# A change to a kernel

A Trainium2 kernel in raw Bass. Each change is traced through the code before it is run; then its result is given, and at the end why.

## The inputs

From the reference program:

~~~python
kernel_name = 'mk_metaformer_d2_conv_nhwc1024_r4_0cff22'
~~~

The reference program's inputs, by name, type and shape:

~~~text
x: float32 [4, 24, 16, 256]
L0_conv_W_qkv: float32 [256, 768]
L0_conv_W_proj: float32 [256, 256]
L0_conv_b_proj: float32 [256]
L0_ffn_gate_w: float32 [256, 8]
L0_ffn_gate_b: float32 [8]
L0_ffn_w1: float32 [8, 256, 1024]
L0_ffn_b1: float32 [8, 1024]
L0_ffn_w2: float32 [8, 1024, 256]
L0_ffn_b2: float32 [8, 256]
L1_conv_W_qkv: float32 [256, 768]
L1_conv_W_proj: float32 [256, 256]
L1_conv_b_proj: float32 [256]
L1_ffn_router_w: float32 [256, 8]
L1_ffn_W1: float32 [8, 256, 1344]
L1_ffn_b1: float32 [8, 1344]
L1_ffn_W2: float32 [8, 672, 256]
L1_ffn_b2: float32 [8, 256]
~~~

## The kernel

This version passes the check below. Parts that the changes do not touch are left out, as marked.

~~~python
from contextlib import ExitStack
import concourse.bass as bass
from concourse import mybir
F32 = mybir.dt.float32
F32R = mybir.dt.float32r
BF16 = mybir.dt.bfloat16
F16 = mybir.dt.float16
I32 = mybir.dt.int32
ALU = mybir.AluOpType
ACT = mybir.ActivationFunctionType
AX = mybir.AxisListType
P = 128
B, N, PIX, C = 4, 24, 16, 256
BN = B * N
TOKENS = B * N * PIX
TILES = TOKENS // P
KC = C // P
HEADS, HD = 16, 16
HPH = P // HD
GROUP = 4
HGROUPS = HEADS // GROUP
NPT = P // PIX
E, TOPK = 8, 2
# ... lines 24 to 28 left out
TAB = MAX_BLOCKS + MAX_BLOCKS % 2
ROW_CHUNKS = 4
# ... lines 31 to 36 stand in the diff
V_BANKS = (6, 7, 4)
FOLD_MM, FOLD = 3, 7
PIECES = 4
# ... lines 40 to 51 left out
STACK_LOW, STACK_BIAS_LOW, STACK_ROWS = 64, 96, 98
# ... lines 53 to 56 left out
class LayerSems:
    def __init__(self, sem, L):
        self.conv_in = sem(f"conv_in_{L}")
        self.route_in = sem(f"route_in_{L}")
        self.var = sem(f"var_{L}")
        self.std = sem(f"std_{L}")
        self.rstd = sem(f"rstd_{L}")
# ... lines 64 to 80 left out
        self.o_act = sem(f"o_act_{L}")
# ... lines 82 to 85 left out
        self.xn2 = sem(f"xn2_{L}")
        self.lg = sem(f"lg_{L}")
        self.top2 = sem(f"top2_{L}")
# ... lines 89 to 91 left out
        self.hot_rows = sem(f"hot_rows_{L}")
        self.hot_blk = sem(f"hot_blk_{L}")
# ... lines 94 to 99 stand in the diff
        self.gcol = sem(f"gcol_{L}")
        self.scol = sem(f"scol_{L}")
# ... lines 102 to 123 left out
def metaformer(nc, x, conv_w, ffn_w, out):
    with ExitStack() as ctx:
        def sb(name, shape, dt=F32):
            return ctx.enter_context(nc.sbuf_tensor(name, shape, dt))
        def sem(name):
            return ctx.enter_context(nc.semaphore(name))
        banks = ctx.enter_context(nc.psum_tensor("banks", [P, 8, 512], F32))
        bank = [banks[:, i, :] for i in range(8)]
# ... lines 132 to 134 left out
        with nc.sbuf_tensor("seed_rows", [P, SEED_ROWS * SEED_WIDE], F32) as seed_rows:
            pass
        xres_all = sb("xres", [P, TILES, C + E])
        region_d = sb("region_d", [P, SEED_ROWS * SEED_WIDE - TILES * (C + E)])
        xres = xres_all[:, :, 0:C]
        x_logits = xres_all[:, :, C:C + E]
        with nc.sbuf_tensor("region_a", [P, 4096], F32) as region_a:
            pass
        with nc.sbuf_tensor("onehot_blk", [P, GROUPS, 4, TAB, 2], BF16) as onehot_blk:
# ... lines 144 to 151 left out
        with nc.sbuf_tensor("region_b", [P, KC * TOKENS], F32) as region_b:
# ... lines 153 to 155 left out
        wqkv = sb("wqkv", [P, KC, 3 * C + E])
        wproj = sb("wproj", [P, KC, C + E])
# ... lines 158 to 167 left out
        outT = region_b[:, :].rearrange("p (k n q) -> p k n q", k=KC, q=PIX)
# ... lines 169 to 176 left out
        table_out = sb("table_out", [P, 5])
        std = sb("std", [P, TILES])
        eps_col = sb("eps_col", [P, 2])
        rstd = sb("rstd", [P, TILES])
        less_mean = sb("less_mean", [P, TILES])
        xn2 = raw[:, 1, 0:TILES * C].rearrange("p (i c) -> p i c", i=TILES)
        logits = sb("logits", [P, TILES, E])
        all_ones = sb("all_ones", [P, P])
        b_col = sb("b_col", [P, KC])
        b_route = sb("b_route", [P, KC, E])
        b_logit = sb("b_logit", [P, E])
        wprojT = sb("wprojT", [P, KC, C])
# ... lines 189 to 228 left out
        ident = sb("ident", [P, P])
# ... lines 230 to 249 left out
        lay = [LayerSems(sem, L) for L in range(2)]
# ... lines 251 to 253 left out
        fold_mm = sem("fold_mm")
        fold = sem("fold")
# ... lines 256 to 262 left out
        dve_chain = sem("dve_chain")
        rows_go = sem("rows_go")
        swept = sem("swept")
        seed_dma = sem("seed_dma")
# ... lines 267 to 273 stand in the diff
            eng.wait_ge(s.xn, min(tiles, ACT_TILES))
            if tiles > ACT_TILES:
# ... lines 276 to 348 left out
        def _(sp):
# ... lines 350 to 365 left out
            def load_seed(L, e):
# ... lines 367 to 369 left out
                if not FFN[L].tail:
                    sp.dma_start(row[:, wide:wide + C], ffn_w[L][5][e].partition_broadcast(P)).then_inc(seed_dma, 16)
                    seeds[0] += 1
            def seed_loaded():
                sp.wait_ge(seed_dma, 16 * seeds[0])
                sp.sem_inc(seed_in, 1)
            def load_expert(L, e, half):
# ... lines 377 to 389 left out
                for part, (to, src, end) in enumerate(parts):
                    pieces = -(-end // (WORDS[L] // PIECES))
                    if e >= SLOTS + 2:
                        sp.wait_ge(lay[L].w_lo, PIECES * (e - 2) + pieces)
                        if pieces == -(-f.wide // (WORDS[L] // PIECES)):
                            load_seed(L, e - 1)
                    elif 1 <= e <= SLOTS:
                        sp.wait_ge(lay[L].pool_split, PIECES * (e - 1) + pieces)
                    done = part_in[part] if e < SLOTS else raw_dma[half]
                    sp.dma_start(to, src).then_inc(done, 16)
                    if part == PIECES - 1:
                        for to, src in stacked:
                            sp.dma_start(to, src).then_inc(done, 16)
# ... lines 403 to 406 left out
            def expert_loaded(L, half):
                sp.wait_ge(raw_dma[half], 16 * loads[half])
                sp.sem_inc(lay[L].raw_ready, 1)
# ... lines 410 to 414 left out
            for L in range(2):
                s = lay[L]
# ... lines 417 to 420 left out
                dst = (mid_dram, out_rows)[L].rearrange("(i p) c -> p i c", p=P)
# ... lines 422 to 430 stand in the diff
                sp.wait_ge(s.gathered, 16)
# ... lines 432 to 437 left out
                if L == 0:
                    load_conv(1)
                    sp.wait_ge(s.lg, 1)
# ... lines 441 to 444 left out
                sp.wait_ge(s.w_lo, PIECES * (E - 2) + 1)
                load_seed(L, E - 1)
                seed_loaded()
                if L == 0:
                    sp.wait_ge(s.w_lo, PIECES * E)
                    load_expert(1, 0, 0)
                    sp.wait_ge(s.tab, 2)
                    blocks = block_count(sp)
                    sp.wait_ge(s.gated, blocks)
                    sp.wait_ge(s.added, 16 * (blocks - 2))
                    sp.sem_inc(s.moe_done, 1)
                    load_x(1, mid_dram)
            sp.wait_ge(lay[1].tab, 2)
            sp.wait_ge(lay[1].added, 16 * block_count(sp))
            sp.sem_inc(lay[1].moe_done, 1)
        @block.gpsimd
        def _(pool):
# ... lines 462 to 508 left out
            for L in range(2):
                s = lay[L]
                w = WORDS[L] // PIECES
                for q in range(PIECES * SLOTS):
# ... lines 513 to 516 left out
                    if L == 1 and q == 0:
                        pool.wait_ge(last_hot, 4)
                        pool.wait_ge(lay[0].moe_done, 1)
# ... lines 520 to 524 left out
                                                w_hi[stack[0], e, stack[1]].bitcast(F32), ALU.subtract))
                    pool.tensor_tensor(w_lo[:, e, at], raw[:, 0, at], w_hi[:, e, at].bitcast(F32), ALU.subtract
# ... lines 527 to 533 stand in the diff
                        pool.wait_ge(s.xT_mm, b - 1)
                        pool.wait_ge(s.gathered, 16 * (b - 1))
# ... lines 536 to 542 left out
                def scatter(b, rows, n):
# ... lines 544 to 549 left out
                    pool.indirect_dma_start(out=acc, out_offset=bass.IndirectOffsetOnAxis(ap=scol[:, n:n + 1], axis=0),
                                            in_=rows, in_offset=None, bounds_check=TOKENS - 1,
# ... lines 552 to 557 stand in the diff
                        scatter(b - 1, y_half(1 - half), 1 - half)
                pool.wait_ge(s.tab, 2)
# ... lines 560 to 579 left out
        def _(act):
            def high_pieces(L, p, end):
                s, f = lay[L], FFN[L]
                w = WORDS[L] // PIECES
                for q in range(p, end):
# ... lines 585 to 587 left out
                    nc.scalar.copy(w_hi[:, q // PIECES, at], raw[:, 0, at]).then_inc(s.first_hi, 1)
            for L in range(2):
                s, f = lay[L], FFN[L]
                def first_high(p, end):
                    high_pieces(L, p, end)
                def deviations(g, second):
                    act.wait_ge(s.var, TILES * second + 4 * (g + 1))
                    nc.scalar.activation(std[:, 4 * g:4 * g + 4], mean_var[:, 4 * g:4 * g + 4, 1], ACT.Sqrt,
                                         bias=eps_col[:, second:second + 1]).then_inc(s.std, 1)
                def normalise(tiles):
                    act.wait_ge(s.rstd, tiles.start // 4 + 1)
                    for i in tiles:
                        nc.scalar.activation(xn[:, i, :], xres[:, i, :], ACT.Identity,
                                             bias=less_mean[:, i:i + 1], scale=rstd[:, i:i + 1]).then_inc(s.xn, 1)
# ... lines 602 to 617 left out
                normalise(range(ahead, 8))
                for j in range(2, 6):
# ... lines 620 to 626 stand in the diff
                def exponentials(g):
                    act.wait_ge(s.sub, g + 1)
                    for h in range(GROUP * g, GROUP * (g + 1)):
                        o = (h - GROUP * g) * BN
                        exps = nc.scalar.activation(probs[:, h, :], bank[g][0:BN, o:o + BN], ACT.Exp,
                                                    bias=less_max[:, h:h + 1], accum_out=row_sum[:, h:h + 1])
                    exps.then_inc(s.expd, 1)
                def attn_out(g):
                    act.wait_ge(s.aT_mm, g + 1)
                    nc.scalar.copy(attnT[:, GROUP * g:GROUP * g + GROUP, :],
                                   bank[g][0:BN, 0:GROUP * BN].rearrange("p (h n) -> p h n", h=GROUP)
                                   ).then_inc(s.aT, 1)
                if L == 0:
                    first_high(0, 1)
                values_out(0)
                first_high(*((1, 2), (4, 5))[L])
                values_out(1)
                first_high(*((2, 3), (5, 6))[L])
                values_out(2)
                first_high(*((3, 4), (6, 7))[L])
# ... lines 647 to 649 left out
                first_high(*((4, 5), (7, 8))[L])
                exponentials(2)
# ... lines 652 to 661 stand in the diff
                values_out(7)
# ... lines 663 to 669 stand in the diff
                        act.wait_ge(s.aT_mm, HGROUPS)
                    nc.scalar.copy(o_sb[:, :, 2 * HD * j:2 * HD * (j + 1)].rearrange("p q (h d) -> p h q d", h=2),
# ... lines 672 to 696 stand in the diff
                nc.scalar.activation(small[:, 0, :], small[:, 0, :], ACT.Exp).then_inc(s.exp8, 1)
                act.wait_ge(s.tab, 2)
                if f.tail:
                    nc.scalar.copy(bank[5][STACK_BIAS_LOW:P, 3 * P:4 * P], one_rows[STACK_BIAS_LOW:P, :]
                                   ).then_inc(s.bias_hot, 1)
                def xT_high(b):
# ... lines 703 to 705 left out
                    nc.scalar.copy(xT_hi[:, :, :], bank[7][:, 0:C].rearrange("p (k s) -> p k s", k=KC)
# ... lines 707 to 716 left out
                def split(q, b):
                    act.wait_ge(s.e_mm, b - 1)
                    act.wait_ge(s.raw_ready, q // PIECES + 1)
                    for rows, at in piece_parts(L, q, 0):
                        copy = nc.scalar.copy(w_hi[rows, (q // PIECES) % SLOTS, at], raw[rows, (q // PIECES) % 2, at])
                    copy.then_inc(s.w_hi, 1)
# ... lines 723 to 766 left out
                xT_high(0)
                block_loop(act, step, 1, s.tab)
# ... lines 769 to 774 stand in the diff
            nc.vector.memset(all_ones[:, :], 1.0).then_inc(busy_ready, 1)
            for n in range(2):
                nc.vector.memset(eps_col[:, n:n + 1], LN_EPS[n])
            nchain, nstat = [0], [0]
            for L in range(2):
                s, f = lay[L], FFN[L]
                def chain(ins):
                    nchain[0] += 1
                    ins.then_inc(dve_chain, 1)
                    dve.wait_ge(dve_chain, nchain[0])
                def sums_of(tiles):
                    for i in tiles:
                        nc.vector.bn_stats(stats[:, i, :], xres[:, i, :]).then_inc(stat, 1)
                    nstat[0] += len(tiles)
                def stats_of(tiles):
                    dve.wait_ge(stat, nstat[0])
                    for i in tiles:
                        nc.vector.bn_aggr(mean_var[:, i, :], stats[:, i, :]).then_inc(s.var, 1)
                def reciprocals(g, second):
                    dve.wait_ge(s.std, 3 * second + g + 1)
                    tiles = slice(4 * g, 4 * g + 4)
                    chain(nc.vector.reciprocal(rstd[:, tiles], std[:, tiles]))
                    if 3 * second + g < 5:
                        less_means(g)
                def less_means(g):
                    tiles = slice(4 * g, 4 * g + 4)
                    nc.vector.scalar_tensor_tensor(out=less_mean[:, tiles], in0=mean_var[:, tiles, 0], scalar=-1.0,
                                                   in1=rstd[:, tiles], op0=ALU.mult, op1=ALU.mult).then_inc(s.rstd, 1)
                def normalise(i, dst, done):
                    nc.vector.tensor_scalar(dst[:, i, :], xres[:, i, :], mean_var[:, i, 0:1], rstd[:, i:i + 1],
                                            ALU.subtract, ALU.mult).then_inc(done, 1)
                def centre():
                    dve.wait_ge(fold_mm, FOLD_MM * L + 1)
                    dve.wait_ge(s.route_in, 48 if L == 0 else 32)
                    centred = wqkv[:, :, 3 * C:3 * C + E]
# ... lines 810 to 819 stand in the diff
                    dve.wait_ge(lay[0].xn2, TILES)
                    dve.wait_ge(lay[0].moe_done, 1)
                def x_here(j):
# ... lines 823 to 830 left out
                    sums_of(range(2 * j, 2 * j + 2))
                for g in range(3):
# ... lines 833 to 836 left out
                    stats_of(range(4 * g, 4 * g + 4))
                    if L == 0 and g == 0:
                        reciprocals(0, 0)
                if L == 0:
                    centre()
                reciprocals(2, 0)
                dve.wait_ge(s.rstd, 3)
# ... lines 844 to 847 left out
                for j in range(6):
                    dve.wait_ge(s.xnT, j + 1)
# ... lines 850 to 855 stand in the diff
                for k in range(KC):
                    nc.vector.tensor_tensor(qmask[:, HPH * k:HPH * (k + 1), :],
                                            qk[:, 0, k, :].unsqueeze(1).to_broadcast([P, HPH, BN]),
                                            q_mask[:, :].unsqueeze(2).to_broadcast([P, HPH, BN]),
                                            ALU.mult).then_inc(s.qm, 1)
# ... lines 861 to 867 left out
                def sm_back(g):
                    dve.wait_ge(s.expd, g + 1)
                    chain(nc.vector.reciprocal(row_sum[:, heads(g)], row_sum[:, heads(g)]))
                    nc.vector.tensor_tensor(probs[:, heads(g), :], probs[:, heads(g), :],
                                            row_sum[:, heads(g)].unsqueeze(2).to_broadcast([BN, GROUP, BN]),
                                            ALU.mult).then_inc(s.attn, 1)
                dve.wait_ge(s.conv_in, 48)
                wait_xn(dve, s, TILES)
# ... lines 876 to 891 stand in the diff
                    tiles = slice(4 * g, 4 * g + 4)
                    nc.vector.tensor_tensor(xres[:, tiles, :], xres[:, tiles, :],
                                            bproj[:, :].unsqueeze(1).to_broadcast([P, 4, C]), ALU.add).then_inc(s.b_added, 1)
                for j in range(1, 8, 2):
                    dve.wait_ge(s.av_mm, j + 1)
                    if j == 1:
                        dve.wait_ge(s.aT_mm, HGROUPS)
                    nc.vector.tensor_copy(o_sb[:, :, 2 * HD * j:2 * HD * (j + 1)].rearrange("p q (h d) -> p h q d", h=2),
                                          bank[j % 4][0:BN, :].rearrange("p (h q d) -> p h q d", h=2, q=PIX)
# ... lines 901 to 908 stand in the diff
                dve.wait_ge(s.av_mm, 8)
# ... lines 910 to 915 left out
                dve.wait_ge(fold, FOLD * (L + 1))
                chain(nc.vector.tensor_tensor(x_logits, x_logits, tiles_bc(std[:, :]), ALU.mult))
                nc.vector.tensor_tensor(x_logits, x_logits, experts_bc(b_logit[:, :]), ALU.add).then_inc(x_part, 1)
                dve.wait_ge(x_part, L + 1)
                def add_projected(j):
                    dve.wait_ge(s.y_mm, j + 1)
                    pair = slice(2 * (j % 4), 2 * (j % 4) + 2)
# ... lines 923 to 932 stand in the diff
                                                           0.0, ALU.mult, ALU.add))
                        first = nc.vector.scalar_tensor_tensor(out=pick[:, k, :, :], in0=nth[:, :, :], scalar=1.0,
                                                               in1=cand[:, :, :], op0=ALU.is_equal, op1=ALU.mult)
                        if k == 0:
                            chain(first)
                            chain(nc.vector.scalar_tensor_tensor(out=lg2[:, :, :], in0=pick[:, 0, :, :], scalar=NEG,
                                                                 in1=cur, op0=ALU.mult, op1=ALU.add))
                            cur = lg2[:, :, :]
                    first.then_inc(s.top2, 1)
# ... lines 942 to 949 stand in the diff
                    if j in (2, 4):
                        reciprocals(j // 2 - 1, 1)
                if L == 0:
                    reciprocals(2, 1)
                    dve.wait_ge(s.rstd, 5)
                    dve.wait_ge(const_done, 2)
                    chain(nc.vector.tensor_tensor(logits[:, :, :], x_logits, tiles_bc(rstd[:, :]), ALU.mult))
                    nc.vector.tensor_tensor(logits[:, :, :], logits[:, :, :], experts_bc(broute[:, :]), ALU.add
                                            ).then_inc(s.lg, 1)
                    less_means(2)
                    dve.wait_ge(s.lg, 1)
                    top_two(logits[:, :, :])
                    chain(nc.vector.tensor_tensor(prob8[:, :, :], logits[:, :, :], tiles_bc(m_top[:, 0, :]),
# ... lines 963 to 971 stand in the diff
                total = bank[4][:, E * TILES:2 * E * TILES].rearrange("p (e i) -> p e i", e=E)
                flat = "p e i -> p (e i)"
                chain(nc.vector.tensor_tensor_scan(incl[:, :, :].rearrange(flat), scan_keep[:, :, :].rearrange(flat),
                                                   total.rearrange(flat), 0.0, ALU.mult, ALU.add))
# ... lines 976 to 978 left out
                chain(nc.vector.tensor_tensor_scan(first_slot[:, :], scan_keep[:, 0, 1:2 + E], slots_of[:, :], 0.0,
                                                   ALU.mult, ALU.add))
                chain(nc.vector.tensor_tensor(slot_of[:, :, :].rearrange("p i e -> p e i"), place[:, :, :],
                                              first_slot[:, 0:E].unsqueeze(2).to_broadcast([P, E, TILES]), ALU.add))
                chain(nc.vector.tensor_tensor(term[:, :, :, :], slot_of[:, :, :].unsqueeze(1)
                                              .to_broadcast([P, TOPK, TILES, E]), pick[:, :, :, :], ALU.mult))
# ... lines 985 to 992 left out
                nc.vector.tensor_tensor(token_blk, blk_hot[:, :, :, :],
                                        pairs_bc(token_id[:, :, :].rearrange("p k i -> p (k i)"), TAB), ALU.mult
# ... lines 995 to 997 left out
                for c in range(ROW_CHUNKS):
                    groups = slice(c * step_groups, (c + 1) * step_groups)
                    nc.vector.tensor_tensor(onehot_row[:, groups, :, :],
                                            less_iota[:, :, :].unsqueeze(1).to_broadcast([P, step_groups, P, 2]),
# ... lines 1002 to 1010 stand in the diff
                                        ).then_inc(s.tab, 1)
                nc.vector.tensor_scalar(id_sb[:, 0, :], bank[5][:, 0:TAB], -1.0, None, ALU.add)
                chain(nc.vector.tensor_scalar(endblk[:, :], first_slot[:, 1:1 + E], 1.0 / P, None, ALU.mult))
# ... lines 1014 to 1046 left out
                def gate_bias(b):
# ... lines 1048 to 1051 left out
                    nc.vector.tensor_scalar(gated_bias[:, :], seed_row(L, e % SEED_ROWS)[:, f.wide:f.wide + C],
                                            col(gate_tab, b), None, ALU.mult).then_inc(s.gated, 1)
# ... lines 1054 to 1090 left out
                def step(b, ahead=True, last=False, left=0):
# ... lines 1092 to 1126 left out
                    if after(b, 1):
# ... lines 1128 to 1134 left out
                        if f.tail:
                            nc.vector.tensor_scalar(rows, bank[6][:, 0:C], col(gate_tab, b - 1), None,
                                                    ALU.mult).then_inc(s.e_sb, 1)
                        else:
                            nc.vector.scalar_tensor_tensor(out=rows, in0=bank[6][:, 0:C],
                                                           scalar=col(gate_tab, b - 1), in1=gated_bias[:, :],
                                                           op0=ALU.mult, op1=ALU.add).then_inc(s.e_sb, 1)
# ... lines 1142 to 1146 left out
        @block.tensor
        def _(pe):
# ... lines 1149 to 1156 left out
            def column_sums(route_in, there):
                pe.wait_ge(route_in, there)
# ... lines 1159 to 1164 stand in the diff
            pe.wait_ge(busy_ready, 2)
            for L in range(2):
                s, f = lay[L], FFN[L]
                for j in range(6):
                    wait_xn(pe, s, 2 * j + 2)
                    for i in range(2):
                        for k in range(KC):
                            mm = pe.transpose(bank[XT_BANKS[j]][:, (2 * i + k) * P:(2 * i + k + 1) * P],
                                              xn[:, 2 * j + i, k * P:(k + 1) * P], ident[:, :])
                    mm.then_inc(s.xnT_mm, 1)
# ... lines 1175 to 1178 left out
                def values(j):
                    for q in (2 * j, 2 * j + 1):
# ... lines 1181 to 1184 left out
                        for k in range(KC):
                            of_pixel = xnT[:, k, :].rearrange("p (n q) -> p q n", q=PIX)[:, q, :]
                            mm = pe.matmul(bank[V_BANKS[q % 3]][0:BN, 0:C + E], of_pixel,
                                           wqkv[:, k, 2 * C:3 * C + E], start=(k == 0), stop=(k == KC - 1))
                        mm.then_inc(s.v_mm, 1)
                def scores(g):
# ... lines 1191 to 1193 left out
                    for h in range(GROUP * g, GROUP * (g + 1)):
                        o = (h - GROUP * g) * BN
                        mm = pe.matmul(bank[g][0:BN, o:o + BN], qmask[:, h, :], kT[:, h // HPH, :],
                                       start=False, stop=(h % GROUP == GROUP - 1))
                    mm.then_inc(s.s_mm, 1)
                def attn_transpose(g):
                    pe.wait_ge(s.attn, g + 1)
                    for h in range(GROUP * g, GROUP * (g + 1)):
                        o = (h - GROUP * g) * BN
                        mm = pe.transpose(bank[g][0:BN, o:o + BN], probs[:, h, :], ident[0:BN, 0:BN])
# ... lines 1204 to 1210 stand in the diff
                    for m in range(KC):
                        for k in range(KC):
                            o = (KC * v + m) * BN
                            mm = pe.matmul(bank[5][:, o:o + BN], wqkv[:, k, v * C + m * P:v * C + (m + 1) * P],
                                           xm[:, :, k, :], start=(k == 0), stop=(k == KC - 1))
                mm.then_inc(s.qk_mm, 1)
# ... lines 1217 to 1219 left out
                scores(0)
                scores(1)
# ... lines 1222 to 1243 stand in the diff
                attn_transpose(2)
                attn_transpose(3)
                values(7)
                pe.wait_ge(s.v, PIX)
                for j in range(8):
                    pe.wait_ge(s.aT, min(j + 1, HGROUPS))
                    if j >= 4:
                        pe.wait_ge((s.o_act, s.o_dve)[j % 2], (j - 4) // 2 + 1)
                    for h in (2 * j, 2 * j + 1):
                        o = (h - 2 * j) * C
                        mm = pe.matmul(bank[j % 4][0:BN, o:o + C], attnT[:, h, :], v_sb[:, :, h * HD:(h + 1) * HD],
                                       start=True, stop=True)
                    mm.then_inc(s.av_mm, 1)
                for j in range(8):
                    k, q0 = j // 4, 4 * (j % 4)
                    if j % 4 == 0:
                        pe.wait_ge(s.o_act, 2 * (k + 1))
                        pe.wait_ge(s.o_dve, 2 * (k + 1))
                    if j >= 4:
                        pe.wait_ge((s.o_act, s.o_dve)[j % 2], 4 + (j - 4) // 2 + 1)
                    for q in range(4):
                        mm = pe.transpose(bank[4 + j % 4][:, q * BN:(q + 1) * BN], o_sb[:, q0 + q, k * P:(k + 1) * P],
                                          ident[0:BN, 0:BN])
                    mm.then_inc(s.oT_mm, 1)
                pe.wait_ge(s.o_act, 8)
                pe.wait_ge(s.o_dve, 8)
                pe.wait_ge(fold, FOLD * L + 6)
                for j in range(6):
                    if j >= 4:
                        pe.wait_ge(s.attn, HGROUPS + j - 3)
                    for i in range(2):
                        n = NPT * (2 * j + i)
                        for k in range(KC):
                            mm = pe.matmul(bank[2 * (j % 4) + i][:, 0:C + E], outT[:, k, n:n + NPT, :], wproj[:, k, :],
                                           start=(k == 0), stop=(k == KC - 1))
                    mm.then_inc(s.y_mm, 1)
                pe.wait_ge(s.attn, HGROUPS + 4)
                keep_busy(BUSY_TOP, 7)
                pe.wait_ge(s.top2, 1)
                if L == 0:
                    pe.wait_ge(const_done, 2)
                for n, m in ((0, after_or_at), (1, ones)):
                    for k in range(TOPK):
                        mm = pe.matmul(bank[4][:, n * E * TILES:(n + 1) * E * TILES], m[:, :],
                                       pick[:, k, :, :].rearrange("p i e -> p e i"), start=(k == 0), stop=(k == TOPK - 1))
                    mm.then_inc(s.cnt_mm, 1)
                keep_busy(BUSY_LIST, 0)
                pe.wait_ge(s.hot_blk, 1)
                for j in range(PAIRS):
                    if j % (PAIRS // ROW_CHUNKS) == 0:
                        pe.wait_ge(s.hot_rows, j // (PAIRS // ROW_CHUNKS) + 1)
                    mm = pe.matmul(bank[5][:, 0:TAB], of_pair(onehot_row, j), of_pair(token_blk, j),
# ... lines 1296 to 1303 left out
                def x_transpose(b, half):
# ... lines 1305 to 1310 left out
                    for k in range(KC):
                        mm = pe.transpose(bank[7][:, k * P:(k + 1) * P], rows[:, k * P:(k + 1) * P], ident[:, :])
# ... lines 1313 to 1316 left out
                def first_product(b, e):
# ... lines 1318 to 1321 left out
                    for n, c in enumerate(order):
# ... lines 1323 to 1325 left out
                        for k in range(KC):
                            mm = product(bank[c][:, 0:f.chunk], xT_hi[:, k, :], xT_lo[:, k, :], high[:, k, cs],
                                         low[:, k, cs], False, k == KC - 1, onto=True)
                        mm.then_inc(s.h_mm, 1)
                def h_transpose(b):
                    for j in range(2):
# ... lines 1332 to 1334 left out
                        for k in range(f.tiles[j].start, f.tiles[j].stop):
# ... lines 1336 to 1340 left out
                            mm = pe.transpose(bank[4 + j][0:rows, o:o + P], tile, ident[:, :])
                        mm.then_inc(s.hT_mm, 1)
                def second_product(b, e):
# ... lines 1344 to 1347 left out
                    for k in range(f.full):
# ... lines 1349 to 1351 left out
                        mm = product(bank[6][:, 0:C], hT_hi[:, k, :], hT_lo[:, k, :], high[:, k, :], low[:, k, :],
                                     k == 0, k == f.kt - 1)
                    if f.tail:
                        mm = pe.matmul(bank[6][:, 0:C], hT_hi[0:STACK_ROWS, f.full, :], high[0:STACK_ROWS, f.full, :],
# ... lines 1356 to 1371 left out
                for j in range(PAIRS):
                    mm = pe.matmul(bank[6][:, 0:3 * TAB], of_pair(onehot_row, j), onehot_blk[:, j // 2, 1:4, :, j % 2],
                                   start=(j == 0), stop=(j == PAIRS - 1))
                mm.then_inc(s.tab_mm, 1)
# ... lines 1376 to 1387 left out
                def last_rows(j, n):
                    for i in range(2):
                        mm = pe.matmul(bank[XT_BANKS[j]][:, i * C:(i + 1) * C], last_hots[n][:, 2 * j + i, :], last_y[n],
# ... lines 1391 to 1402 left out
                if L == 0:
                    for j in range(*EARLY_PAIRS):
                        last_rows(j, 0)
                    column_sums(lay[1].route_in, 32)
                    pe.wait_ge(last_hot, 4)
                    pe.wait_ge(s.e_sb, blocks)
                    for j in range(6):
# ... lines 1410 to 1415 stand in the diff
        'L1_ffn_router_w', 'L1_ffn_W1', 'L1_ffn_b1', 'L1_ffn_W2', 'L1_ffn_b2']
# ... lines 1417 to 1434 left out
~~~

## The check

Each version is built for the chip and then run in the instruction-level simulator with its race detector on. The run must end, and the outputs must be finite and agree with the reference within bounds. A version can fail by a data race, a semaphore race, a deadlock, NaN or inf, wrong values, a read of memory that it has not written, or a refusal by the build. The simulator fills memory that was never written with NaN and refuses most reads of bytes that still belong to an earlier tile. The race detector takes semaphore waits and drains, with what follows from them, as order. Queue order serves between TensorE's matmuls and transposes, except in the row-tile case below; on another engine it does not order a compute instruction's write after an earlier compute instruction's read, whatever the distance. It also counts as data races, when nothing orders them, two engines on one PSUM bank and 32-partition quadrant, reads included; two matmuls from different row tiles of one tiling mode into one bank and quadrant; and two Pool instructions in which different Q7 cores both read or both write the same 16 partitions, the cores being counted from each operand's start partition. A wait on an engine's compute instruction covers its earlier compute instructions. Most reads of SBUF or PSUM bytes last written under another tensor's name are refused, padding included.

## Change 1, to the kernel above

~~~diff
--- before.py
+++ after.py
@@ -31,6 +31,7 @@
 BUSY_LOAD, BUSY_TOP, BUSY_LIST, BUSY_GATHER, BUSY_LAYER, BUSY_LAST, BUSY_CHUNK = 18, 28, 16, 12, 4, 4, 5
 XT_BANKS = (2, 3, 7, 0, 1, 4)
 EARLY_PAIRS = (1, 2)
+FOLD_PAIRS = (1, 3)
 HELD_SPLIT = 10
 SLOTS = 3
 SEED_ROWS = 4
@@ -94,6 +95,7 @@
         self.tab_mm = sem(f"tab_mm_{L}")
         self.tab = sem(f"tab_{L}")
         self.seeded = sem(f"seeded_{L}")
+        self.rows_out = sem(f"rows_out_{L}")
         self.store = sem(f"store_{L}")
         self.gathered_first = sem(f"gathered_first_{L}")
         self.gathered = sem(f"gathered_{L}")
@@ -267,7 +269,7 @@
         seed_in = sem("seed_in")
         part_in = [sem(f"part_in{i}") for i in range(PIECES)]
         raw_dma = [sem(f"raw_dma{i}") for i in range(2)]
-        block = ctx.enter_context(nc.Block())
+        block = ctx.enter_context(nc.Block(no_gpsimd_drain=True))
         def pair_of(xT, j):
             return xT[:, :, 2 * j * P:2 * (j + 1) * P].rearrange("p k (i t) -> p i k t", i=2)
         def wait_xn(eng, s, tiles):
@@ -422,9 +424,11 @@
                 xn_v = xn_dram.rearrange("(i p) c -> p i c", p=P)
                 for g in range(3):
                     sp.wait_ge(s.xn2, 4 * (g + 1))
-                    sp.dma_start(xn_v[:, 4 * g:4 * g + 4, :], xn2[:, 4 * g:4 * g + 4, :]).then_inc(s.store, 16)
+                    sp.dma_start(xn_v[:, 4 * g:4 * g + 4, :], xn2[:, 4 * g:4 * g + 4, :]).then_inc(s.rows_out, 16)
                     sp.dma_start(dst[:, 4 * g:4 * g + 4, :], xres[:, 4 * g:4 * g + 4, :]).then_inc(s.store, 16)
-                sp.wait_ge(s.store, 6 * 16)
+                sp.wait_ge(s.rows_out, 3 * 16)
+                sp.wait_ge(s.store, 3 * 16)
+                sp.wait_ge(s.top2, 1)
                 load_seed(L, 0)
                 seed_loaded()
                 sp.wait_ge(s.gathered_first, 16)
@@ -527,7 +531,7 @@
                                        ).then_inc(s.pool_split, 1)
                 pool.wait_ge(s.pool_split, PIECES * SLOTS)
                 acc = (mid_dram, out_rows)[L]
-                pool.wait_ge(s.store, 6 * 16)
+                pool.wait_ge(s.rows_out, 3 * 16)
                 pool.wait_ge(s.tab, 1)
                 def gather(b, half):
                     if after(b, 2):
@@ -552,6 +556,7 @@
                                             oob_is_err=False, compute_op=ALU.add).then_inc(s.added, 16)
                 gather(0, 0)
                 gather(1, 1)
+                pool.wait_ge(s.store, 3 * 16)
                 def step(b, half=0):
                     gather(b + 2, half)
                     if after(b, 1):
@@ -620,7 +625,7 @@
                     transposed(j)
                 def values_out(j):
                     if L == 1 and j == 0:
-                        act.wait_ge(lay[0].store, 96)
+                        act.wait_ge(lay[0].rows_out, 48)
                     for q in (2 * j, 2 * j + 1):
                         act.wait_ge(s.v_mm, q + 1)
                         nc.scalar.copy(v_sb[:, q, :], bank[V_BANKS[q % 3]][0:BN, 0:C + E]).then_inc(s.v, 1)
@@ -652,10 +657,12 @@
                 values_out(4)
                 exponentials(3)
                 values_out(5)
+                if L == 0:
+                    first_high(5, 6)
                 attn_out(0)
                 attn_out(1)
                 if L == 0:
-                    first_high(5, 6)
+                    first_high(6, 7)
                 values_out(6)
                 attn_out(2)
                 attn_out(3)
@@ -663,7 +670,7 @@
                 act.wait_ge(fold, FOLD * (L + 1))
                 act.dma_start(x_logits_dram.rearrange("(n q) e -> n q e", q=PIX), v_logits[:, :, :]
                               ).then_inc(scores_dma, 16)
-                first_high(*((6, 8), (8, 9))[L])
+                first_high(*((7, 9), (8, 9))[L])
                 for j in range(0, 8, 2):
                     act.wait_ge(s.av_mm, j + 1)
                     if j == 0:
@@ -672,25 +679,24 @@
                                    bank[j % 4][0:BN, :].rearrange("p (h q d) -> p h q d", h=2, q=PIX)
                                    ).then_inc(s.o_act, 1)
                     if j < 4:
-                        first_high(8 + L + j // 2, 9 + L + j // 2)
+                        first_high(9 + j // 2, 10 + j // 2)
                 act.wait_ge(scores_dma, 16 * (2 * L + 1))
                 act.dma_start(x_logits, x_logits_dram.rearrange("(i p) e -> p i e", p=P)
                               ).then_inc(scores_dma, 16)
                 for j in range(0, 8, 2):
                     act.wait_ge(s.oT_mm, j + 1)
-                    nc.scalar.copy(outT[:, j // 4, :, 4 * (j % 4):4 * (j % 4) + 4].rearrange("p n q -> p q n"),
-                                   bank[4 + j % 4][:, 0:4 * BN].rearrange("p (q n) -> p q n", q=4)).then_inc(s.o_act, 1)
-                first_high(10 + L, 12)
+                    nc.scalar.copy(outT[:, j // 4, :, 4 * (j % 4):4 * (j % 4) + 4],
+                                   bank[4 + j % 4][:, 0:4 * BN].rearrange("p (q n) -> p n q", q=4)).then_inc(s.o_act, 1)
+                first_high(11, 12)
                 nc.scalar.activation(table_out[0:BN, 2 * L:2 * L + 1], row_sum[:, 0:1], ACT.Sqrt)
                 for g in range(3):
                     deviations(g, 1)
-                    if g == 2:
-                        act.wait_ge(s.std, 6)
-                        nc.scalar.activation(table_out[:, 2 * L + 1:2 * L + 2], std[:, 0:1], ACT.Exp)
                     act.wait_ge(s.rstd, 4 + g)
                     for i in range(4 * g, 4 * g + 4):
                         nc.scalar.activation(xn2[:, i, :], xres[:, i, :], ACT.Identity,
                                              bias=less_mean[:, i:i + 1], scale=rstd[:, i:i + 1]).then_inc(s.xn2, 1)
+                act.wait_ge(s.std, 6)
+                nc.scalar.activation(table_out[:, 2 * L + 1:2 * L + 2], std[:, 0:1], ACT.Exp)
                 act.wait_ge(s.top2, 2)
                 if L == 0:
                     nc.scalar.activation(prob8[:, :, :], prob8[:, :, :], ACT.Exp).then_inc(s.exp8, 1)
@@ -769,6 +775,16 @@
                 if L == 0:
                     high_pieces(1, 0, PIECES)
                     nc.scalar.activation(table_out[:, 4:5], all_ones[:, 0:1], ACT.Sqrt)
+                    act.wait_ge(fold, FOLD + 1)
+                    for k in range(KC):
+                        nc.scalar.activation(b_route[:, k, :], wqkv[:, k, 3 * C:3 * C + E], ACT.Identity,
+                                             scale=b_col[:, k:k + 1]).then_inc(fold, 1)
+                    act.wait_ge(fold_mm, FOLD_MM + 2)
+                    nc.scalar.copy(wprojT[:, :, :], bank[5][:, :].rearrange("p (k c) -> p k c", k=KC)).then_inc(fold, 1)
+                    act.wait_ge(fold_mm, FOLD_MM + 3)
+                    nc.scalar.copy(wproj[:, :, C:C + E], bank[5][:, 0:KC * E].rearrange("p (k e) -> p k e", k=KC)
+                                   ).then_inc(fold, 1)
+                    nc.scalar.copy(b_logit[:, :], bank[5][:, KC * E:KC * E + E]).then_inc(fold, 1)
         @block.vector
         def _(dve):
             nc.vector.memset(busy_in[:, :], 0.0).then_inc(busy_ready, 1)
@@ -810,10 +826,11 @@
                     nc.vector.scalar_tensor_tensor(out=centred, in0=bank[5][:, 0:E].unsqueeze(1).to_broadcast([P, KC, E]),
                                                    scalar=-1.0 / C, in1=wroute[:, :, :], op0=ALU.mult, op1=ALU.add
                                                    ).then_inc(fold, 1)
+                def bias_logits():
                     dve.wait_ge(fold, FOLD * L + 1)
                     for k in range(KC):
-                        nc.vector.tensor_scalar(b_route[:, k, :], centred[:, k, :], b_col[:, k:k + 1], None, ALU.mult
-                                                ).then_inc(fold, 1)
+                        nc.vector.tensor_scalar(b_route[:, k, :], wqkv[:, k, 3 * C:3 * C + E], b_col[:, k:k + 1], None,
+                                                ALU.mult).then_inc(fold, 1)
                 if L == 1:
                     centre()
                     dve.wait_ge(lay[0].std, 6)
@@ -850,6 +867,8 @@
                     nc.vector.tensor_reduce(xm[:, 2 * j:2 * j + 2, :, :].rearrange("p i k n -> p (i k n)"),
                                             bank[XT_BANKS[j]][:, :].rearrange("p (n q) -> p n q", q=PIX), AX.X, ALU.add
                                             ).then_inc(s.xm, 1)
+                if L == 0:
+                    bias_logits()
                 dve.wait_ge(s.qk_mm, 1)
                 qk = bank[5][:, 0:4 * BN].rearrange("p (v k n) -> p v k n", v=2, k=KC)
                 nc.vector.tensor_copy(kT[:, :, :], qk[:, 1, :, :]).then_inc(s.k_sb, 1)
@@ -876,16 +895,18 @@
                 for g in range(HGROUPS + 1):
                     if g < HGROUPS:
                         sm_front(g)
-                    if g == HGROUPS - 1:
-                        dve.wait_ge(fold_mm, FOLD_MM * L + 2)
+                    if L == 0 and g == HGROUPS - 1:
+                        dve.wait_ge(fold_mm, 2)
                         nc.vector.tensor_copy(wprojT[:, :, :], bank[5][:, :].rearrange("p (k c) -> p k c", k=KC)
                                               ).then_inc(fold, 1)
                     if g >= 1:
                         sm_back(g - 1)
-                dve.wait_ge(fold_mm, FOLD_MM * L + 3)
-                nc.vector.tensor_copy(wproj[:, :, C:C + E], bank[5][:, 0:KC * E].rearrange("p (k e) -> p k e", k=KC)
-                                      ).then_inc(fold, 1)
-                nc.vector.tensor_copy(b_logit[:, :], bank[5][:, KC * E:KC * E + E]).then_inc(fold, 1)
+                if L == 0:
+                    dve.wait_ge(fold_mm, 3)
+                    nc.vector.tensor_copy(wproj[:, :, C:C + E], bank[5][:, 0:KC * E].rearrange("p (k e) -> p k e", k=KC)
+                                          ).then_inc(fold, 1)
+                    nc.vector.tensor_copy(b_logit[:, :], bank[5][:, KC * E:KC * E + E]).then_inc(fold, 1)
+                dve.wait_ge(fold, FOLD * L + 6)
                 dve.wait_ge(s.v, PIX)
                 nc.vector.tensor_copy(v_logits[:, :, :], v_sb[:, :, C:C + E]).then_inc(fold, 1)
                 for g in range(3):
@@ -901,8 +922,8 @@
                                           ).then_inc(s.o_dve, 1)
                 for j in range(1, 8, 2):
                     dve.wait_ge(s.oT_mm, j + 1)
-                    nc.vector.tensor_copy(outT[:, j // 4, :, 4 * (j % 4):4 * (j % 4) + 4].rearrange("p n q -> p q n"),
-                                          bank[4 + j % 4][:, 0:4 * BN].rearrange("p (q n) -> p q n", q=4)
+                    nc.vector.tensor_copy(outT[:, j // 4, :, 4 * (j % 4):4 * (j % 4) + 4],
+                                          bank[4 + j % 4][:, 0:4 * BN].rearrange("p (q n) -> p n q", q=4)
                                           ).then_inc(s.o_dve, 1)
                 dve.wait_ge(s.std, 3)
                 wait_xn(dve, s, TILES)
@@ -923,10 +944,12 @@
                     tiles = slice(2 * j, 2 * j + 2)
                     nc.vector.tensor_tensor(xres_all[:, tiles, :], xres_all[:, tiles, :], banks[:, pair, 0:C + E], ALU.add
                                             ).then_inc(s.attn, 1)
-                def top_two(cur):
+                def top_two(cur, between=None):
                     for k in range(TOPK):
                         chain(nc.vector.tensor_reduce(m_top[:, k, :], cur, AX.X, ALU.max))
                         chain(nc.vector.tensor_tensor(cand[:, :, :], cur, tiles_bc(m_top[:, k, :]), ALU.is_equal))
+                        if k == 0 and between is not None:
+                            between()
                         chain(nc.vector.tensor_tensor_scan(nth[:, :, :].rearrange("p i e -> p (i e)"),
                                                            tie_keep[:, :, :].rearrange("p i e -> p (i e)"),
                                                            cand[:, :, :].rearrange("p i e -> p (i e)"),
@@ -942,8 +965,6 @@
                 for j in range(6):
                     add_projected(j)
                     dve.wait_ge(s.attn, HGROUPS + j + 1)
-                    if L == 1 and j == 5:
-                        break
                     sums_of(range(2 * j, 2 * j + 2))
                     if j % 2 == 1:
                         stats_of(range(2 * j - 2, 2 * j + 2))
@@ -963,9 +984,11 @@
                                                   ALU.subtract))
                     nc.vector.tensor_tensor(small[:, 0, :], m_top[:, 1, :], m_top[:, 0, :], ALU.subtract).then_inc(s.top2, 1)
                 else:
-                    top_two(x_logits)
-                    sums_of(range(10, 12))
-                    stats_of(range(8, 12))
+                    def last_scales():
+                        reciprocals(2, 1)
+                        dve.wait_ge(dve_chain, nchain[0])
+                        less_means(2)
+                    top_two(x_logits, last_scales)
                     chain(nc.vector.tensor_tensor(small[:, 0, :], m_top[:, 1, :], m_top[:, 0, :], ALU.subtract))
                 dve.wait_ge(s.cnt_mm, 2)
                 from_here = bank[4][:, 0:E * TILES].rearrange("p (e i) -> p e i", e=E)
@@ -1002,9 +1025,7 @@
                                             pairs_bc(less_row[:, 2 * groups.start:2 * groups.stop], P),
                                             ALU.is_equal).then_inc(s.hot_rows, 1)
                 if L == 1:
-                    reciprocals(2, 1)
-                    dve.wait_ge(dve_chain, nchain[0])
-                    less_means(2)
+                    dve.wait_ge(s.rstd, 6)
                     nc.vector.tensor_tensor(small[:, 0, :], small[:, 0, :], rstd[:, :], ALU.mult).then_inc(s.top2, 1)
                 dve.wait_ge(s.tab_mm, 1)
                 nc.vector.tensor_scalar(gather_tab[:, 0:TAB], bank[5][:, 0:TAB], -1.0, 0.0, ALU.add, ALU.max
@@ -1159,6 +1180,22 @@
                 for k in range(KC):
                     mm = pe.matmul(bank[5][:, 0:E], all_ones[:, :], wroute[:, k, :], start=(k == 0), stop=(k == KC - 1))
                 mm.then_inc(fold_mm, 1)
+            def wproj_transpose():
+                for kd in range(KC):
+                    for k in range(KC):
+                        mm = pe.transpose(bank[5][:, (KC * kd + k) * P:(KC * kd + k + 1) * P],
+                                          wproj[:, k, kd * P:(kd + 1) * P], ident[:, :])
+                mm.then_inc(fold_mm, 1)
+            def fold_router(of):
+                pe.wait_ge(fold, FOLD * of + 4)
+                for k in range(KC):
+                    for kd in range(KC):
+                        pe.matmul(bank[5][:, k * E:(k + 1) * E], wprojT[:, kd, k * P:(k + 1) * P],
+                                  wqkv[:, kd, 3 * C:3 * C + E], start=(kd == 0), stop=(kd == KC - 1))
+                for k in range(KC):
+                    mm = pe.matmul(bank[5][:, KC * E:KC * E + E], all_ones[:, :], b_route[:, k, :],
+                                   start=(k == 0), stop=(k == KC - 1))
+                mm.then_inc(fold_mm, 1)
             pe.wait_ge(busy_ready, 1)
             keep_busy(BUSY_LOAD, 7)
             pe.wait_ge(const_done, 1)
@@ -1204,7 +1241,7 @@
                     mm.then_inc(s.aT_mm, 1)
                 pe.wait_ge(s.xnT, 6)
                 pe.wait_ge(s.conv_in, 48)
-                pe.wait_ge(fold, FOLD * L + 1)
+                pe.wait_ge(fold, FOLD * L + (1, 6)[L])
                 values(0)
                 pe.wait_ge(s.xm, 6)
                 for v in range(2):
@@ -1222,22 +1259,12 @@
                 values(3)
                 scores(2)
                 scores(3)
-                for kd in range(KC):
-                    for k in range(KC):
-                        mm = pe.transpose(bank[5][:, (KC * kd + k) * P:(KC * kd + k + 1) * P],
-                                          wproj[:, k, kd * P:(kd + 1) * P], ident[:, :])
-                mm.then_inc(fold_mm, 1)
+                if L == 0:
+                    wproj_transpose()
                 values(4)
                 values(5)
-                pe.wait_ge(fold, FOLD * L + 4)
-                for k in range(KC):
-                    for kd in range(KC):
-                        pe.matmul(bank[5][:, k * E:(k + 1) * E], wprojT[:, kd, k * P:(k + 1) * P],
-                                  wqkv[:, kd, 3 * C:3 * C + E], start=(kd == 0), stop=(kd == KC - 1))
-                for k in range(KC):
-                    mm = pe.matmul(bank[5][:, KC * E:KC * E + E], all_ones[:, :], b_route[:, k, :],
-                                   start=(k == 0), stop=(k == KC - 1))
-                mm.then_inc(fold_mm, 1)
+                if L == 0:
+                    fold_router(L)
                 attn_transpose(0)
                 attn_transpose(1)
                 values(6)
@@ -1410,6 +1437,12 @@
                         if j >= EARLY_PAIRS[1]:
                             last_rows(j, 0)
                         last_rows(j, 1).then_inc(rows_mm, 1)
+                        if j == FOLD_PAIRS[0]:
+                            pe.wait_ge(lay[1].conv_in, 48)
+                            pe.wait_ge(fold, FOLD + 1)
+                            wproj_transpose()
+                        if j == FOLD_PAIRS[1]:
+                            fold_router(1)
                     keep_busy(BUSY_LAYER, 6)
 _INS = ['x', 'L0_conv_W_qkv', 'L0_conv_W_proj', 'L0_conv_b_proj', 'L0_ffn_gate_w', 'L0_ffn_gate_b', 'L0_ffn_w1',
         'L0_ffn_b1', 'L0_ffn_w2', 'L0_ffn_b2', 'L1_conv_W_qkv', 'L1_conv_W_proj', 'L1_conv_b_proj',
~~~

### Trace

1. Hunks in order.
 - Constant `FOLD_PAIRS = (1, 3)`; new semaphore `rows_out`; `Block(no_gpsimd_drain=True)`.
 - SP: the xn2 store now counts on `rows_out`, the xres store alone on `store`. Waits become 48, 48 and `top2` 1 before `load_seed(L, 0)`.
 - Pool: gathers wait for `rows_out` 48; `store` 48 is waited for after two gathers.
 - ACT: `values_out` waits for `rows_out`; `first_high` indices shift; the outT copies permute their operands; the Exp preload moves after xn2; L1's fold work is appended at the end of L0.
 - DVE: `bias_logits` splits from `centre`; the wprojT, wproj and b_logit copies are L0 only; `last_scales` runs inside `top_two`; the `break` goes.
 - PE: `wproj_transpose` and `fold_router` become functions, and L1's calls move into L0's `last_rows` loop.

2. Stores. Each of three groups adds 16 to `rows_out` and 16 to `store`, so 3*16 = 48 means all three on each, and no partial value is waited for. The gather reads xn_dram, covered by `rows_out` 48. The scatter accumulates into `acc`, the other store's destination. It is first issued in `step`, after `pool.wait_ge(s.store, 3 * 16)`. The Trainium skill's DMA page warns that an accumulate beside another access of the same bytes loses writes; this wait separates them.

3. Seeds. `seed_rows` covers the bytes of xres_all plus region_d, so `load_seed(L, 0)` may overwrite xres and x_logits. xres readers: the stores (`store` 48) and ACT's xn2 activations (`xn2` 12 before the last store). x_logits readers: in L1, `top_two` uses `cur` in round k = 0 only, and `top2` becomes 1 at the end of round 1. With scales computed earlier in L1, `xn2` no longer implies that; the added `sp.wait_ge(s.top2, 1)` does. In L0 the logits product precedes `less_means(2)`, hence xn2.

4. ACT's weaker wait at L1 `values_out(0)`. Can v_sb overwrite something the xres store still reads? During L0's block loop `split` waits for `raw_ready`, which SP raises through `expert_loaded` after its `store` wait. Both stores are therefore ordered already.

5. `first_high` in L0: 0, 1, 2, 3, 4, then 5 before `attn_out(0)`, 6, `(7, 9)`, 9 at j=0, 10 at j=2, then 11. Twelve pieces, each once. L1: 4 to 7, 8, 9, 10, 11; the final `first_high(11, 12)` also fits. L0 is at most as early as L1 already was at each place, so the slots have no new overlap.

6. outT. The old copy was out[q,n] from in[q,n]; the new one is out[n,q] from bank column q*BN+n. The same element lands at the same address, with strided PSUM reads, which are legal for ACT and DVE.

7. L1 scales. Without the `break`, j=5 runs `sums_of(10..11)` and `stats_of(8..11)`, so `var` reaches 24. ACT: `deviations(2, 1)` waits for 24, after xn2 groups 0 and 1, which need `rstd` 4 and 5 from j = 2 and 4. `std` becomes 6. DVE in `top_two`, k=0, waits for `std` 6, reciprocal is chained (3+2 = 5, so no automatic `less_means`), then `less_means(2)` makes `rstd` 6. No cycle. `chain` uses the shared counter `nchain`, so nested calls stay in step. `small` times rstd reads the chained reciprocal. ACT's xn2 tiles 8 to 11 now come earlier in L1, as L0 already does.

8. `fold` counts. L0: centre 1, bias 2 and 3, wprojT 4, wproj 5, b_logit 6, v_logits 7, all DVE. L1: DVE centre 8; ACT 9 and 10 (b_route), 11 (wprojT), 12 and 13; DVE v_logits 14 after `dve.wait_ge(fold, FOLD*L+6)` = 13. Could another engine's increment satisfy a wait early? ACT begins at 8, which only DVE can supply; PE's 11 needs all three ACT increments; 14 comes only after 13. Each count has one meaning.

9. `fold_mm`: L0 gives 1, 2, 3. At the end of L0 `column_sums` gives 4, j=1 transpose 5, j=3 router 6. ACT waits for FOLD_MM+2 = 5 and +3 = 6; DVE's L1 centre for 4. All match.

10. Bank 5 at the end of L0: column_sums writes it, DVE centre reads it and raises `fold` 8, PE waits for 8 and transposes over all 512 columns, ACT copies and raises 11, PE waits for 11 and writes columns 0 to 23, ACT copies and raises 13, and L1's PE waits for 13 before `values(0)` and hence before the qk products. Engines alternate, as the PSUM page's rule by bank and quadrant demands. The interleaved `last_rows` uses XT_BANKS 2, 3, 7, 0, 1, 4, so the start flags do not clear each other. Earlier block users of bank 5 end before PE passes the `hT_lo` waits of `second_product(blocks - 1, e_last)`, which stands ahead of `column_sums`. The router's three accumulation groups are issued one after another, each closed before the next start.

11. New ACT operands. b_col: written by the route DMA; DVE's centre waited for `route_in` 32 before `fold` 8, so ACT inherits that order. wqkv's last E columns come from centre itself. PE reads wproj after `lay[1].conv_in` 48; ACT writes only columns C to C+E. b_route, wprojT and b_logit are own tensors, and L0's last readers precede DVE's entry to L1. In L1 DVE's b_logit add waits for 14. A [P,1] scale and PSUM input are legal for ACT.

12. Deadlock in that stretch. PE at j=1 waits for DVE centre, the first act of DVE's L1, needing `fold_mm` 4 issued before the loop. `conv_in` comes from SP's `load_conv(1)`, far earlier. PE at j=3 waits for ACT, which must first finish `high_pieces(1, 0, PIECES)`. Its pieces come from `load_expert(1, 0, 0)`, issued after `w_lo` 32 and before `load_x(1)`, so `rows_mm` is not needed there. The inner waits of `high_pieces` (lines 585 to 587) are left out; the printed lines show no return edge.

13. `bias_logits` in L0 runs after the xm reductions; `fold` 1 was its own centre, and PE's `fold_router(0)` waits for 4. The moved Exp preload reads std after `std` 6, ACT's own sixth increment. With no Pool drain at block exit, SP still waits for `added` 16*blocks, so the output writes have landed. Whether the builder takes the keyword is not printed.

14. Weighing: no fault followed. The riskiest new access is ACT's shared use of bank 5 across the layer boundary, closed by `pe.wait_ge(fold, FOLD * L + (1, 6)[L])`. Left-out waits in `high_pieces` and the gather's destination remain a small doubt. A pass is forecast.

Verdict before the run: it passes the check (chance of passing: 85 in 100).

### Result

The version passed the check. It also gave the right result on a Trainium2 chip.

## Why change 1 passed

A near version failed with a data race:

~~~text
RaceCondition: Single-core race (core 0)
WRITE(seed_rows) without proper synchronization with prior op READ(xres) which is DVE instruction #454, but this WRITE is only synchronized with DVE instructions through #451. The current op is SDMA packets on HWDGE queue of SP (qSPDynamicHW) engines 0,1,2,3,4,5,6,7,8,9,10,11,12,13,14,15 (#111 on engine 0).
[cut]
~~~

From that version to this one:

~~~diff
--- before.py
+++ after.py
@@ -429,4 +429,5 @@
                 sp.wait_ge(s.rows_out, 3 * 16)
                 sp.wait_ge(s.store, 3 * 16)
+                sp.wait_ge(s.top2, 1)
                 load_seed(L, 0)
                 seed_loaded()
~~~

The easiest place to break is the start of the seed loads. `seed_rows` covers the same bytes as `xres_all`, and `x_logits = xres_all[:, :, C:C + E]` lies in that tensor. In L1, `top_two(x_logits, last_scales)` now runs `less_means(2)` between the `is_equal` and the scan of round k = 0. ACT's last xn2 tiles, and then both stores, can therefore finish while DVE still has to read `x_logits`: the store counts imply `rstd` 6, not the end of `top_two`.

The near version lacks only `sp.wait_ge(s.top2, 1)`. Its message fits instruction by instruction. After `less_means(2)` come the scan, the `first` product and the `lg2` product with `in1=cur`, which is still `x_logits`. If #451 is `less_means(2)`, the third after it is #454, the READ(xres) named. The message gives instruction numbers and tensor names but no code lines, so this pairing is likely.

In this version `first.then_inc(s.top2, 1)` comes after round k = 1, when `cur` has become `lg2`. SP's wait for it therefore covers the read. In L0 the product that reads `x_logits` stands before `less_means(2)`, so the stores already imply it.

The deciding rule comes from the check: a DMA write needs a wait or an explicit drain, or what follows from them, that covers the earlier compute read.

The trace in hindsight. Step 3 decided it: it named the `x_logits` read in round k = 0, saw that `xn2` no longer implies it in L1, and closed it with `sp.wait_ge(s.top2, 1)`. Step 14 ranked bank 5 as riskiest instead; the near run shows the seed overwrite was a live risk, and has nothing on bank 5.

Step 4 rested on left-out `expert_loaded` calls and on an unprinted home for `v_sb`; step 12 on the left-out waits in `high_pieces`; step 13 on whether the builder takes `no_gpsimd_drain`. The pass settles these for the check: it builds, ends and shows no race.

To carry over. When a semaphore increment is moved earlier within an engine's stream, recheck each DMA that reuses memory on the strength of that count: list the reads that now come after the increment and find a wait that covers the last one.
